# A change to a kernel

A Trainium2 kernel in Tile. Each change is traced through the code before it is run; then its result is given, and at the end why.

## The reference

~~~python
import numpy as np
import jax
import jax.numpy as jnp
def _softmax(x, axis=-1):
    return jax.nn.softmax(x, axis=axis)
def _gelu(x):
    return jax.nn.gelu(x, approximate=True)
def _silu(x):
    return jax.nn.silu(x)
def _sigmoid(x):
    return jax.nn.sigmoid(x)
def _layernorm(x, axis=-1, eps=1e-05):
    m = jnp.mean(x, axis=axis, keepdims=True)
    v = jnp.var(x, axis=axis, keepdims=True)
    return (x - m) / jnp.sqrt(v + eps)
def _scatter_add(tgt, idx, src, axis=0):
    return tgt.at[idx].add(src)
def _segment_sum(src, seg, n):
    return jax.ops.segment_sum(src, seg, n)
kernel_name = 'mk_gnn_preln_d1_gnn_r8_0cdbfd'
def setup_inputs(seed: int=0):
    np.random.seed(seed)
    _w = jnp.asarray
    def _rec_inputs():
        import jax
        import jax.numpy as jnp
        _gk = jax.random.key(seed)
        x = -0.0008691 + 1 * jax.random.normal(jax.random.fold_in(_gk, 1), (6250, 128), jnp.float32)
        _s = jax.random.randint(jax.random.fold_in(_gk, 2), (100000,), 0, 6250, jnp.int32)
        _d = jax.random.randint(jax.random.fold_in(_gk, 3), (100000,), 0, 6250, jnp.int32)
        _loop = jnp.arange(6250, dtype=jnp.int32)
        src = jnp.concatenate([_s, _d, _loop])
        dst = jnp.concatenate([_d, _s, _loop])
        _o = jnp.argsort(dst, stable=True)
        src = src[_o]
        dst = dst[_o]
        return (x, src, dst)
    x, src, dst = _rec_inputs()
    def _L0_gnn_setup():
        import jax, jax.numpy as jnp
        import numpy as np
        N_NODES = 1250
        N_EDGES = 80000
        IN_CH = 128
        OUT_CH = 128
        key = jax.random.key(seed)
        k1, k2, k3, k4 = jax.random.split(key, 4)
        x = jax.random.normal(k1, (N_NODES, IN_CH), dtype=jnp.float32)
        edge_index = jax.random.randint(k2, (2, N_EDGES), 0, N_NODES, dtype=jnp.int64)
        bound = 1.0 / np.sqrt(2 * IN_CH)
        W = jax.random.uniform(k3, (OUT_CH, 2 * IN_CH), dtype=jnp.float32, minval=-bound, maxval=bound)
        b = jax.random.uniform(k4, (OUT_CH,), dtype=jnp.float32, minval=-bound, maxval=bound)
        return {'x': x, 'W': W, 'b': b, 'edge_index': edge_index}
    _L0_gnn_all = _L0_gnn_setup()
    _L0_gnn_in = {k: v for k, v in _L0_gnn_all.items() if k in ('W', 'b')}
    del _L0_gnn_all
    return {'x': x, 'src': src, 'dst': dst, 'L0_gnn_W': _L0_gnn_in['W'], 'L0_gnn_b': _L0_gnn_in['b']}
def reference(x, src, dst, L0_gnn_W, L0_gnn_b):
    import jax
    import jax.numpy as jnp
    def _L0_gnn_ref(x, W, b, edge_index):
        import jax, jax.numpy as jnp
        import numpy as np
        N_NODES = 1250
        N_EDGES = 80000
        IN_CH = 128
        OUT_CH = 128
        src, dst = (edge_index[0], edge_index[1])
        x_i = x[dst]
        x_j = x[src]
        feat = jnp.concatenate([x_i, x_j - x_i], axis=-1)
        msg = feat @ W.T + b
        out = jax.ops.segment_max(msg, dst, num_segments=x.shape[0])
        return jnp.where(jnp.isfinite(out), out, 0.0)
    edge_index = jnp.stack([src, dst])
    h = jnp.maximum(_layernorm(x, axis=-1), 0.0)
    x = x + _L0_gnn_ref(h, L0_gnn_W, L0_gnn_b, edge_index)
    return x
_drawn_inputs = setup_inputs
def setup_inputs(seed=0):
    import zlib
    import numpy as np
    out = dict(_drawn_inputs(seed))
    spreads = {}
    factors = {}
    for name, (base, spread) in spreads.items():
        noise = np.random.default_rng([zlib.crc32(name.encode()), seed]).standard_normal(out[name].shape)
        drawn = base * np.exp(spread * noise) if base else spread * noise
        out[name] = jnp.asarray(drawn.astype(out[name].dtype))
    for name, factor in factors.items():
        out[name] = (out[name] * factor).astype(out[name].dtype)
    return out
~~~

## The kernel

This version passes the check below. Parts that the changes do not touch are left out, as marked.

~~~python
import math
from contextlib import ExitStack
import concourse.bass as bass
import concourse.tile as tile
from concourse import mybir
from concourse.masks import make_identity
F32 = mybir.dt.float32
F32R = mybir.dt.float32r
F16 = mybir.dt.float16
BF16 = mybir.dt.bfloat16
I32 = mybir.dt.int32
I16 = mybir.dt.int16
# ... lines 13 to 15 left out
DRAM = bass.MemoryType.DRAM
P = 128
FMAX = float.fromhex("0x1.fffffep+127")
FMAXR = float.fromhex("0x1.ffep+127")
VMAX = 1.0e30
WMAX = 1.0e30
EPS = 1e-5
MAGIC = 12582912.0
L = 125
LD = 49
WIN = 1792
# ... lines 27 to 33 stand in the diff
MENDK = 64
U = 8
GB = 6
TL = 10
UL = 6
MID = 62
SQ = 64
WN = 14
PB = 12
DB = PB + 13
def divisor_near(n, target, most):
    return min((d for d in range(1, most + 1) if n % d == 0), key=lambda d: abs(d - target))
def gnn_kernel(tc, x, src, dst, W, b, out):
    nc = tc.nc
    N, C = x.shape
    E = src.shape[0]
    Q = N // L
    assert C == P and Q * L == N and Q <= 50 and P * LD >= N and E >= 2 * HWIN and N < 1 << DB - PB
# ... lines 52 to 58 stand in the diff
    deg = E / N
    near = [min(max(round((P * i + P / 2) / deg - WN / 2), 0), LD - WN) for i in range(NBLK)]
    DPARTS = ((0, 4, 172), (4, 8, 208), (8, 12, 236), (12, 16, 264), (16, 20, 300), (20, 24, 336), (24, 28, 368), (28, 32, 400),
              (32, LD, GR + 1))
    V = nc.vector
    G_ = nc.gpsimd
    A_ = nc.scalar
    T_ = nc.tensor
    S_ = nc.sync
    NPAD = P * LD
    def at(ap, offset, pattern):
        return bass.AP(tensor=ap.tensor, offset=ap.offset + offset, ap=pattern)
    def gather(o, table, idx):
        G_.indirect_dma_start(out=o, out_offset=None, in_=table,
                              in_offset=bass.IndirectOffsetOnAxis(ap=idx, axis=0))
    def iota(o, pattern, base, mult):
        G_.iota(o, pattern=pattern, base=base, channel_multiplier=mult, allow_small_or_imprecise_dtypes=True)
    with ExitStack() as ctx:
        const = ctx.enter_context(tc.tile_pool(name="const", bufs=1))
        dram = ctx.enter_context(tc.tile_pool(name="dram", bufs=1, space=DRAM))
# ... lines 79 to 85 stand in the diff
        ident = const.tile([P, P], F32, name="ident")
        wT = const.tile([P, 2 * C], F32, name="wT")
        bb = const.tile([L, C], F32, name="bb")
        eps = const.tile([L, 1], F32, name="eps")
        with ExitStack() as body:
            body.enter_context(tc.manual_schedule())
            keep = body.enter_context(tc.tile_pool(name="keep", bufs=1))
            identb = keep.tile([P, P], BF16, name="identb")
            Bp = keep.tile([L + 1, 2, Q, C], F32R, name="Bp")
            Sel = keep.tile([P, Q, L + 1], F16, name="Sel")
            acc = keep.tile([P, Q * (L + 1)], F32, name="acc")
            X = keep.tile([P, Q * C], F32, name="X")
            IQ = keep.tile([P, Q, NBLK], BF16, name="IQ")
# ... lines 99 to 101 left out
            TQ, TD, TV = (T3[:, i] for i in range(3))
            Vb = [keep.tile([P, 512], F16, name=f"Vb{i}") for i in range(2)]
            zero = keep.tile([P, 512], BF16, name="zero")
            ridx = keep.tile([P, GR], I32, name="ridx")
            slim = keep.tile([P, GR], F32, name="slim")
            lane_dl = keep.tile([P, NS], I32, name="lane_dl")
            badc = keep.tile([P, 32], F32, name="badc")
            ones = keep.tile([P, P], F32, name="ones")
            nbias = keep.tile([P, LD + 1], F32, name="nbias")
            ends = keep.tile([P, LD + 1], F32, name="ends")
# ... lines 112 to 115 left out
            over_ = keep.tile([P, 1], F32, name="over_")
# ... lines 117 to 123 left out
            def gather_group():
                i = state["gathered"]
                state["gathered"] = i + 1
                for j in range(U):
                    k = i * U + j
                    gather(ring(i)[:, j], Bt[:, :], ridx[:, k:k + 1])
            def stream_step():
                k = state["ran"]
                state["ran"] = k + 1
                i, j = divmod(k, U)
                G = ring(i)
                if state["prev"] is not None:
                    V.scalar_tensor_tensor(G[:, j], state["prev"], slim[:, k:k + 1], G[:, j],
                                           op0=ALU.min, op1=ALU.max)
                state["prev"] = G[:, j]
                if k == GR - 1:
                    V.tensor_tensor(mend, mend, G[:, j], ALU.max)
                    S_.dma_start(M_v[:, GR + 1], mend)
                if j == U - 1:
                    S_.dma_start(M_v[:, 1 + i * U:1 + i * U + U], G)
            with ExitStack() as pre:
                pool = pre.enter_context(tc.tile_pool(name="pre", bufs=1))
# ... lines 146 to 152 stand in the diff
                    for p0, p1, o in ((1, 113, STEP - HWIN), (113, P - 1, 113 * STEP - HWIN), (0, 1, 0),
                                      (P - 1, P, E - 2 * HWIN)):
                        e.dma_start(win0[p0:p1, c0:c0 + HWIN], at(dst, o + c0, [[STEP, p1 - p0], [1, HWIN]]))
                w_sb = pool.tile([P, 2 * C], F32, name="w_sb")
                bsrc = pool.tile([33, C], F32, name="bsrc")
                x_l = x.rearrange("(l q) c -> l q c", q=Q)
                Bt_l = Bt[:N].rearrange("(l q) c -> l q c", q=Q)
                XA_l = XA.rearrange("(l q) c -> l q c", q=Q)
                xs = X[:L].rearrange("l (q c) -> l q c", c=C)
                def load_x(q0):
                    for e, (p0, p1) in zip((S_, S_), PARTS):
                        e.dma_start(xs[p0:p1, q0:q0 + GQ], x_l[p0:p1, q0:q0 + GQ])
                load_x(0)
                S_.dma_start(w_sb, W)
                for r in (0, 32):
                    S_.dma_start(bsrc[r:r + 1], at(b, 0, [[C, 1], [1, C]]))
# ... lines 169 to 193 left out
                mrow16 = pool.tile([1, 2, L + 1], F16, name="mrow16")
# ... lines 195 to 206 left out
                KA = pool.tile([P, 64 + WIN], I16, name="KA")
                KB = pool.tile([P, 64 + WIN], I16, name="KB")
                dlc_ = pool.tile([P, 64 + WIN + 2], BF16, name="dlc_")
                dlc = dlc_[:, 64:64 + WIN]
# ... lines 211 to 226 left out
                def make_sel(q0, q1):
                    V.tensor_tensor(Sel[:, q0:q1],
                                    wmask[:, q0:q1].rearrange("k (q o) -> k q o", o=1).to_broadcast([P, q1 - q0, L + 1]),
                                    wrow.rearrange("k (o m) -> k o m", o=1).to_broadcast([P, q1 - q0, L + 1]), ALU.mult)
                make_sel(0, 30)
                warm = pool.tile([P, 1], F32, name="warm")
                A_.activation(warm, nthr2, AF.Sign)
                sums = pool.tile([P, 2], F32, name="sums")
                begin = pool.tile([P, 1], F32, name="begin")
                begin_i = pool.tile([P, 1], I32, name="begin_i")
                eq = [T3[:, i].rearrange("p l b -> p (l b)") for i in range(3)]
                junk = [t[:, 64:].bitcast(BF16) for t in (KA, KB)]
                for i in range(2):
                    A_.activation(junk[i][:, :HWIN], win0[:, i * HWIN:i * HWIN + HWIN], AF.Sign, scale=2.0, bias=nthr2,
                                  accum_out=sums[:, i:i + 1])
                A_.activation(mrow16[:, 0], mrow[:, 0], AF.Square, bias=half)
                A_.activation(mrow[:, 1], mrow[:, 0], AF.Square, scale=2.0, bias=half)
                V.scalar_tensor_tensor(begin, sums[:, 0:1], -0.5, startc, op0=ALU.mult, op1=ALU.add)
                V.scalar_tensor_tensor(begin, sums[:, 1:2], -0.5, begin, op0=ALU.mult, op1=ALU.add)
# ... lines 246 to 253 stand in the diff
                mv = pool.tile([L, Q, 2], F32, name="mv")
                rstd = pool.tile([L, Q], F32, name="rstd")
                nmr = pool.tile([L, Q], F32, name="nmr")
                def moments(q0, q1):
                    for q in range(q0, q1):
                        V.bn_stats(stats[:, q], xs[:, q])
                    for q in range(q0, q1):
                        V.bn_aggr(mv[:, q], stats[:, q])
                def scales(q0, q1):
                    r = rstd[:, q0:q1]
                    A_.activation(r, mv[:, q0:q1, 1], AF.Sqrt, bias=eps)
                    return lambda: inverse(q0, q1)
                def inverse(q0, q1):
                    r = rstd[:, q0:q1]
                    V.reciprocal(r, r)
                    V.scalar_tensor_tensor(nmr[:, q0:q1], mv[:, q0:q1, 0], -1.0, r, op0=ALU.mult, op1=ALU.mult)
# ... lines 270 to 278 left out
                p = ps_m.tile([P, 512], F32, name="pm")
# ... lines 280 to 283 left out
                scales(0, GQ)()
                V.tensor_copy(identb, ident)
                neg = pool.tile([P, P], BF16, name="neg")
                V.tensor_scalar_mul(neg, identb, -100.0)
                negb = pool.tile([P, P], BF16, name="negb")
                V.tensor_scalar_mul(negb, identb, -1.0)
                for r in range(2):
                    S_.dma_start(Bp[L:L + 1, r].bitcast(F32), at(frow, r * C, [list(frow.ap[0]), [0, Q], [1, C]]))
                S_.dma_start(M_v[:, 0], none)
                V.tensor_copy(IQ, row[:, 0, :Q].rearrange("p (q o) -> p q o", o=1).to_broadcast([P, Q, NBLK]))
                V.tensor_copy(IL, row[:, 1, :LD].rearrange("p (q o) -> p q o", o=1).to_broadcast([P, LD, NBLK]))
                for i in range(NBLK):
                    V.tensor_scalar_add(IW[:, :, i], row[:, 1, :WN], float(near[i]))
                V.tensor_scalar(nbias, row[:, 0], -2.0, -1.0, op0=ALU.mult, op1=ALU.add)
                for j, w_ in enumerate((swin, dwin)):
                    S_.dma_start(SC[j:j + 1], w_[:1, :1])
                for q0 in range(GQ, Q, GQ):
# ... lines 301 to 308 stand in the diff
                for t_, all_, last in ((cnt_x, 2 * LD - WIN, 2 * (LASTD + 1) - WIN), (dpad, LD + 1, LD + 2), (body_m, 1, 0)):
                    G_.memset(t_, float(all_))
                    G_.affine_select(out=t_, in_=t_, compare_op=ALU.not_equal, fill=float(last), base=1 - P,
                                     pattern=[[1, 1]], channel_multiplier=1)
                S_.dma_start(at(Bt, N * C, [[C, NPAD - N], [1, C]]), zero[:NPAD - N, :2 * C].bitcast(F32))
                fl = pool.tile([P, 2 * NBLK], F32, name="fl")
                fin_ = big[:, :2 * C]
                def finite(t, n_, m_, c):
                    for v, op, o in ((VMAX, ALU.is_lt, badc[:m_, c:c + 1]), (-VMAX, ALU.is_gt, badc[:m_, c + 1:c + 2])):
                        V.tensor_scalar(fin_[:m_, :n_], t, v, None, op0=op, op1=ALU.add, accum_out=o)
                        V.tensor_scalar(o, o, -1.0, float(n_), op0=ALU.mult, op1=ALU.add)
                def found():
                    V.tensor_tensor(fl[:, :1], sums[:, :1], sums[:, 1:], ALU.add)
                    V.tensor_tensor(fl[:, :1], fl[:, :1], fl[:, :1], ALU.mult)
                    V.tensor_scalar(fl[:, :1], fl[:, :1], float((2 * HWIN - 1) ** 2), None, op0=ALU.is_ge)
                    V.scalar_tensor_tensor(badc[:, 8:9], lane, 1.0, fl[:, :1], op0=ALU.is_ge, op1=ALU.mult)
# ... lines 325 to 329 left out
                def apart():
                    V.tensor_copy(bs[:, :P], spread.pop("p")[:1, :P])
                    V.tensor_tensor(bs[:, P:2 * P - 1], bs[:, 1:P], bs[:, :P - 1], ALU.subtract)
                    V.tensor_scalar(bs[:, 2 * P:3 * P - 1], bs[:, P:2 * P - 1], float(WIN), None, op0=ALU.is_ge, op1=ALU.add,
                                    accum_out=badc[:1, 9:10])
# ... lines 335 to 344 left out
                def scaled(k):
                    for j in range(2):
                        q = 2 * k + j
                        A_.activation(hs[k % 2][:, j], xs[:, q], AF.Relu, scale=rstd[:, q:q + 1], bias=nmr[:, q:q + 1])
                def turn(k):
                    pt = ps_t.tile([P, 2, P], F32, name="pt")
                    for j in range(2):
                        T_.transpose(pt[:, j, :L], hs[k % 2][:, j], ident[:L, :L])
                    A_.copy(hT[k % 2][:, :, :L], pt[:, :, :L])
                def where(k):
                    g, o = divmod(2 * k, GQ)
                    return g % 2, o
                def product(k):
                    pm = steps[k]["pm"] = ps_m.tile([P, 2, 2 * C], F32, name="pm")
                    T_.matmul(pm[:L], bsel, brow.rearrange("k (o c) -> k o c", o=1).to_broadcast([P, 2, 2 * C]),
                              start=True, stop=False)
                    for j in range(2):
                        T_.matmul(pm[:L, j], hT[k % 2][:, j, :L], wT, start=False, stop=j == 1)
                    if k + 1 < NP_:
                        scaled(k + 1)
# ... lines 365 to 370 stand in the diff
                    T_.matmul(pm[:L, :, :C], negI[:L, :L], Bp[:L, 0, 2 * k:2 * k + 2], start=False, stop=True,
                              skip_group_check=True)
                    A_.copy(stage[:, 2 + g, o:o + 2], pm[:L, :, C:])
                    A_.copy(Bp[:L, 1, 2 * k:2 * k + 2], pm[:L, :, :C])
                    if o + 2 == GQ:
                        q0 = 2 * k + 2 - GQ
# ... lines 377 to 382 stand in the diff
                    for _ in range(min(n, len(micro))):
                        micro.pop(0)()
                scaled(0)
                ln(2)
                vm = pool.tile([P, WIN], BF16, name="vm")
                q16 = pool.tile([P, WIN], BF16, name="q16")
                q2 = eq[2].bitcast(I16)
                d16 = pool.tile([P, WIN], I16, name="d16")
                s16 = pool.tile([P, WIN], I16, name="s16")
                sq = swin[:, :WIN]
                A_.activation(big, sq, AF.Identity, scale=1.0 / Q, bias=kbias)
                V.tensor_scalar(d16, dwin, nthr, None, op0=ALU.add)
                V.tensor_scalar(dlc, d16, 0.0, float(LD + 1), op0=ALU.max, op1=ALU.min)
                V.tensor_scalar(vm, big, MAGIC, -(MAGIC + L), op0=ALU.add, op1=ALU.add)
                V.scalar_tensor_tensor(q2, vm, float(-Q), sq, op0=ALU.mult, op1=ALU.add)
                V.scalar_tensor_tensor(KA[:, 64:], dlc, 64.0, q2, op0=ALU.mult, op1=ALU.add)
                A_.activation(s16, sq, AF.Identity, bias=nthr)
                ln(2)
                A_.activation(big, sq, AF.Copy, scale=float(1 << PB))
# ... lines 402 to 407 stand in the diff
                    e = eq[used["n"] % 3]
                    used["n"] += 1
                    def mm():
                        for c0 in range(0, WIN, 512):
                            c1 = min(c0 + 512, WIN)
                            T_.matmul(dup[:, c0:c1], w, e[:, c0:c1], start=first, stop=last)
                    queue.append(mm)
                    return e
                def flush(keep_):
                    while len(queue) > keep_:
                        queue.pop(0)()
                def shift(s, first=False):
                    e = count(identb, first=first)
                    i1 = KB[:, 65 - s:65 - s + WIN] if s % 2 else KA[:, 64 - s:64 - s + WIN]
# ... lines 422 to 428 stand in the diff
                    V.tensor_tensor(e, dlc, dlc_[:, 64 - SH - 1:64 - SH - 1 + WIN], ALU.is_equal)
                    flush(1)
                def outside(v):
                    e = count(neg)
                    V.tensor_scalar(e, dlc, v, None, op0=ALU.is_equal)
                    flush(1)
                def mine():
                    V.tensor_tensor(own, dlc, s16, ALU.is_equal)
                    def mm():
                        for c0 in range(0, WIN, 512):
                            c1 = min(c0 + 512, WIN)
                            T_.matmul(dup[:, c0:c1], neg, own[:, c0:c1], start=False, stop=False)
                    queue.append(mm)
                    flush(1)
                among = {i: [] for i in range(SH + 1)}
# ... lines 444 to 450 stand in the diff
                among[16] += [lambda: finite(w_sb, 2 * C, P, 18), lambda: finite(bsrc[:1], C, 1, 20)]
                among[6] += [apart]
                later = {}
                for q0, at_ in ((GQ, (1, 2, 3, 5)), (2 * GQ, (8, 10, 11, 13)), (3 * GQ, (17, 19, 20, 22)),
                                (4 * GQ, (26, 28, 29, 31))):
                    among[at_[0]].append(lambda a=q0: moments(a, a + GQ // 2))
                    among[at_[1]].append(lambda a=q0: moments(a + GQ // 2, a + GQ))
                    among[at_[2]].append(lambda a=q0: later.__setitem__(a, scales(a, a + GQ)))
                    among[at_[3]].append(lambda a=q0: later[a]())
                for i in range(1, 35):
                    among[i].append(lambda: ln(1))
                for i, lag in enumerate(lags):
                    shift(lag, i == 0)
                    for f in among[i]:
# ... lines 465 to 521 stand in the diff
                        V.tensor_scalar(mask[:, a:z], pk[:, a + s:z + s], 2 << i, None, op0=ALU.bitwise_and)
                        V.copy_predicated(pk[:, a:z], mask[:, a:z], pk[:, a + s:z + s])
                def turned(s, t, h):
                    h0, h1 = h * 32, h * 32 + 32
                    pt = ps_t.tile([P, 32, NBLK], F32, name="ptb", tag="pt")
                    for j in range(NBLK):
# ... lines 528 to 534 stand in the diff
                    p = ps_m.tile([P, 512], F32, name="pm")
                    T_.matmul(p[:, :n], identb, dlc[:, c0:c1], start=True, stop=False)
# ... lines 537 to 555 stand in the diff
                        f()
# ... lines 557 to 575 stand in the diff
                V.tensor_tensor(own_n[:, :2], own_n[:, :2], own_n[:, 2:], ALU.add)
                V.tensor_tensor(own_n[:, :1], own_n[:, :1], own_n[:, 1:2], ALU.add)
                V.tensor_tensor(badc[:, 6:7], own_n[:, :1], cnt_x, ALU.not_equal)
                dl_b = dlc.rearrange("p (b s) -> p b s", s=P)
                V.tensor_tensor(fl[:, :NBLK], dl_b[:, :, 0], IW[:, 0], ALU.is_lt)
                V.tensor_scalar_min(fl[:, NBLK:], dl_b[:, :, P - 1], float(LD))
                V.tensor_tensor(fl[:, NBLK:], fl[:, NBLK:], IW[:, WN - 1], ALU.is_gt)
                V.tensor_reduce(badc[:, 7:8], fl, axis=mybir.AxisListType.X, op=ALU.add)
                V.tensor_tensor(badc[:, 7:8], badc[:, 7:8], body_m, ALU.mult)
# ... lines 585 to 600 stand in the diff
                V.tensor_scalar(mask[:, :GR], sdl, sdl_f, None, op0=ALU.is_equal, op1=ALU.add, accum_out=heads[:, :1])
                V.scalar_tensor_tensor(heads[:, 1:], heads[:, :1], float(P), lane, op0=ALU.mult, op1=ALU.add)
                p = ps_m.tile([P, 512], F32, name="pm")
                T_.matmul(p[:P - 1, :1], ident[:, 1:], heads[:, 1:], start=True, stop=True)
                V.tensor_scalar(badc[:, 5:6], heads[:, :1], float(MENDK), None, op0=ALU.is_gt)
                V.memset(mend_i, 0)
                V.tensor_copy(mend_i[:P - 1], p[:P - 1, :1])
                S_.dma_start(bb, at(b, 0, [[0, L], [1, C]]))
            with ExitStack() as main:
                Rp = main.enter_context(tc.tile_pool(name="Rp", bufs=1))
                R = Rp.tile([P, LD, C], F32, name="R")
                mid = ExitStack()
                hot = mid.enter_context(tc.tile_pool(name="hot", bufs=1))
                ohp = mid.enter_context(tc.tile_pool(name="ohp", bufs=5))
                two = mid.enter_context(tc.tile_pool(name="two", bufs=2))
                ps_z = mid.enter_context(tc.tile_pool(name="ps_z", bufs=3, space=PSUM))
                ps_s = mid.enter_context(tc.tile_pool(name="ps_s", bufs=2, space=PSUM))
# ... lines 618 to 717 left out
                pairs = [(t, i) for t in range(NT) for i in range(0, Q, 2)]
                def one_hots(t, i):
                    n = cols[t]
                    both = []
                    for j in range(2):
                        z = ps_z.tile([P, 512], F32, name="z")
                        oh = ohp.tile([L + 1, TL * LD], F32R, name="oh")
                        T_.matmul(z[:L + 1, :n], Sel[:, i + j], Vb[t % 2][:, :n], start=True, stop=True)
                        A_.activation(oh[:, :n], z[:L + 1, :n], AF.Relu)
                        both.append(oh)
                    return both
# ... lines 729 to 735 stand in the diff
                        d, k1 = to_get.pop(0)
                        gather(R[:, d], M[:(k1 + 1) * P, :], last_e[:, d:d + 1])
                        n += 1
                def more_rows(to):
                    n = 0
                    while len(between) > fill["most"]:
                        between.pop(0)()
                    while True:
                        if state["gathered"] < NG and state["ran"] > (state["gathered"] - GB + 1) * U:
                            gather_group()
                            get_rows(2)
                            if state["gathered"] == MENDK // U + GB + 2:
                                gather(mend, M[:(MENDK + 1) * P, :], mend_i[:, 0:1])
                            continue
                        if state["ran"] < min(to, GR, state["gathered"] * U):
                            if n and between:
                                between.pop(0)()
                            stream_step()
# ... lines 754 to 764 stand in the diff
                    lo, hi = e1[:, :LD], e1[:, 1:]
                    V.tensor_tensor(has, hi, lo, ALU.is_gt)
                    V.tensor_scalar(late, hi, float(GR), None, op0=ALU.is_gt)
                    V.scalar_tensor_tensor(cross, lo, float(GR), late, op0=ALU.is_lt, op1=ALU.mult)
                    V.scalar_tensor_tensor(idx, late, -(GR - 1.0 / P), hi, op0=ALU.mult, op1=ALU.add)
                    V.tensor_scalar(hi, idx, -1.0, GR + 1.0, op0=ALU.mult, op1=ALU.add)
                    V.tensor_tensor(hi, hi, cross, ALU.mult)
                    V.tensor_tensor(idx, idx, hi, ALU.add)
                    V.scalar_tensor_tensor(idx, idx, float(P), has, op0=ALU.mult, op1=ALU.mult)
                    V.tensor_scalar(last_e, idx, lane, None, op0=ALU.add)
                def judge():
                    z = ps_z.tile([P, 512], F32, name="z")
                    T_.matmul(z[:1, :32], ones[:, :1], badc, start=True, stop=True)
                    bsum = two.tile([1, 1], F32, name="bsum", bufs=1)
                    V.tensor_reduce(bsum, z[:1, :32], axis=mybir.AxisListType.X, op=ALU.add)
                    V.tensor_copy(bad, bsum)
                for k, (t, i) in enumerate(pairs):
                    n = cols[t]
                    c0 = tiles[t][0] * LD
                    if i == 0:
                        acc2 = two.tile([P, 2, TL * LD], F32, name="acc2")
# ... lines 786 to 789 left out
                    for j in range(2):
                        for e in range(2):
                            T_.matmul(ps[:, j, :n], Bp[:, e, i + j], oh[j][:, :n], start=e == 0, stop=e == 1)
                    a = acc2[:, :, :n]
                    if i == 0:
                        o = acc[:, c0:c0 + n].rearrange("c (o n) -> c o n", o=1).to_broadcast([P, 2, n])
# ... lines 796 to 813 stand in the diff
                    if t == 4 and i == 0:
                        judge()
                more_rows(GR)
                get_rows(LD)
                xa = X[:, :LD * C].rearrange("p (d c) -> p d c", c=C)
                for d0, d1 in ((0, LASTD), (LASTD, LD)):
                    for p0, p1 in ((0, 112), (112, P if d0 == 0 else P - 1)):
                        S_.dma_start(xa[p0:p1, d0:d1], at(XA, (p0 * LD + d0) * C, [[LD * C, p1 - p0], [1, (d1 - d0) * C]]))
                mid.close()
                ps_f = main.enter_context(tc.tile_pool(name="ps_f", bufs=4, space=PSUM))
# ... lines 824 to 838 left out
        with tc.If(beyond > 0):
            with tc.tile_pool(name="any", bufs=1) as pool, tc.tile_pool(name="any2", bufs=2) as work, \
                    tc.tile_pool(name="ps_a", bufs=2, space=PSUM) as ps_a:
# ... lines 842 to 859 left out
                for n in range(Q):
# ... lines 861 to 864 left out
                    mask = work.tile([L, C], I32, name="mask")
# ... lines 866 to 888 left out
def kernel(**inputs):
# ... lines 890 to 894 left out
    for name in _INS:
        a = np.ascontiguousarray(inputs[name])
        arrays[f"in_{name}"] = a
        args.append(nc.dram_tensor(f"in_{name}", a.shape, mybir.dt.from_np(a.dtype), kind="ExternalInput").ap())
    args.append(nc.dram_tensor("out_x", inputs["x"].shape, F32, kind="ExternalOutput").ap())
# ... lines 900 to 903 left out
~~~

## The check

Each version is built for the chip and then run in the instruction-level simulator with its race detector on. The run must end, and the outputs must be finite and agree with the reference within bounds. A version can fail by a data race, a semaphore race, a deadlock, NaN or inf, wrong values, a read of memory that it has not written, or a refusal by the build. The simulator fills memory that was never written with NaN and refuses most reads of bytes that still belong to an earlier tile. Tile gives a tile its slot at its first write; tiles of one tag take their slots in the order in which the code first writes them, while other ready work may be reordered; a deadlock over slots is found when the kernel is built. The race detector takes semaphore waits and drains, with what follows from them, as order. Queue order serves between TensorE's matmuls and transposes, except in the row-tile case below; on another engine it does not order a compute instruction's write after an earlier compute instruction's read, whatever the distance. It also counts as data races, when nothing orders them, two engines on one PSUM bank and 32-partition quadrant, reads included; two matmuls from different row tiles of one tiling mode into one bank and quadrant; and two Pool instructions in which different Q7 cores both read or both write the same 16 partitions, the cores being counted from each operand's start partition. A wait on an engine's compute instruction covers its earlier compute instructions. Most reads of SBUF or PSUM bytes last written under another tensor's name are refused, padding included.

## Change 1, to the kernel above

~~~diff
--- before.py
+++ after.py
@@ -27,7 +27,7 @@
 NBLK = WIN // P
 HWIN = 1024
 SH = 41
-NS = 488
+NS = 560
 ST = 576
 OV = 136
 GR = 424
@@ -52,7 +52,7 @@
     KROW = 50
     GQ = 10
     NG = GR // U
-    assert GR % U == 0 and GR + OV <= ST and NS <= ST and 2 * WIN <= 1 << PB
+    assert GR % U == 0 and NS == GR + OV and 2 * (WIN + OV) <= 1 << PB
     STEP = round(E * LD / N)
     LASTD = N - (P - 1) * LD
     PARTS = ((0, 112), (112, L))
@@ -79,7 +79,6 @@
         Bt = dram.tile([NPAD, C], F32, name="Bt")
         XA = dram.tile([N, C], F32, name="XA")
         SC = dram.tile([2, 1], I32, name="SC")
-        LT = dram.tile([P * ST, 1], I32, name="LT")
         M = dram.tile([P * (GR + 2), C], F32, name="M")
         M_v = M.rearrange("(k p) c -> p k c", p=P)
         bad = const.tile([1, 1], I32, name="bad")
@@ -146,7 +145,9 @@
                 ps_d = pre.enter_context(tc.tile_pool(name="ps_d", bufs=1, space=PSUM))
                 ps_t = pre.enter_context(tc.tile_pool(name="ps_t", bufs=2, space=PSUM))
                 ps_m = pre.enter_context(tc.tile_pool(name="ps_m", bufs=2, space=PSUM))
-                dup = ps_d.tile([P, WIN], F32, name="dup")
+                dup_ = ps_d.tile([P, 2048], F32, name="dup")
+                dup = dup_[:, :WIN]
+                idle = dup_[:, WIN:]
                 win0 = T3.rearrange("p t b s -> p (t b s)").bitcast(I32)[:, :2 * HWIN]
                 for c0 in (0, HWIN):
                     e = S_ if c0 == 0 else A_
@@ -246,8 +247,10 @@
                 V.tensor_scalar_min(begin, begin, float(E - WIN))
                 V.tensor_copy(begin_i, begin)
                 swin = pool.tile([P, WIN + 8], I32, name="swin")
-                dwin = pool.tile([P, WIN], I32, name="dwin")
-                big = pool.tile([P, WIN], F32, name="big")
+                pk = pool.tile([P, OV + WIN], I32, name="pk")
+                dwin = pk[:, OV:]
+                big_ = pool.tile([P, OV + WIN], F32, name="big")
+                big = big_[:, :WIN]
                 gather(swin[:, :WIN], src.rearrange("(e o) -> e o", o=1), begin_i[:, 0:1])
                 gather(dwin, dst.rearrange("(e o) -> e o", o=1), begin_i[:, 0:1])
                 stats = pool.tile([L, Q, 6], F32, name="stats")
@@ -301,8 +304,17 @@
                     load_x(q0)
                 kk = pool.tile([P, NS], F32, name="kk")
                 iota(kk, [[1, NS]], 1, 0)
-                lrow = pool.tile([1, P], F32, name="lrow")
-                iota(lrow, [[ST, P]], 0, 0)
+                pads = pool.tile([P, OV], F32, name="pads")
+                iota(pads, [[2, OV]], 0, 0)
+                rows = pool.tile([1, 3, P + 2], F32, name="rows")
+                G_.memset(rows, 0.0)
+                first = pool.tile([P, OV], I32, name="first")
+                G_.memset(first, 0)
+                tick_ = pool.tile([P, 32], BF16, name="tick")
+                pos_h = pool.tile([P, 1], F32, name="pos_h")
+                obias = pool.tile([P, 1], F32, name="obias")
+                G_.memset(pos_h, 0.5)
+                G_.memset(obias, -100.5)
                 cnt_x = pool.tile([P, 1], F32, name="cnt_x")
                 dpad = pool.tile([P, 1], F32, name="dpad")
                 body_m = pool.tile([P, 1], F32, name="body_m")
@@ -365,6 +377,8 @@
                     g, o = where(k)
                     A_.copy(Bp[:L, 0, 2 * k:2 * k + 2], pm[:L, :, :C])
                     A_.copy(stage[:, g, o:o + 2], pm[:L, :, :C])
+                def add_x(q0):
+                    G_.dma_start(out=XA_l[:, q0:q0 + GQ], in_=x_l[:, q0:q0 + GQ], accum_op=ALU.add)
                 def remainder(k):
                     pm = steps[k].pop("pm")
                     g, o = where(k)
@@ -377,6 +391,8 @@
                         for to, j in ((Bt_l, g), (XA_l, 2 + g)):
                             for p0, p1 in PARTS:
                                 S_.dma_start(to[p0:p1, q0:q0 + GQ], stage[p0:p1, j])
+                        if q0 + GQ < Q:
+                            add_x(q0)
                 micro = [f for k in range(NP_) for f in (lambda k=k: turn(k), lambda k=k: product(k),
                                                          lambda k=k: remainder(k))]
                 def ln(n):
@@ -402,6 +418,17 @@
                 ln(2)
                 V.tensor_copy(dlc_[:, 64 + WIN:64 + WIN + 1], dpad)
                 V.tensor_scalar_add(q16, q2, float(-Q * L))
+                ticks = {"n": 0}
+                def keep_on(n, first=False):
+                    for i in range(n):
+                        T_.matmul(idle, identb, zero[:, :256], start=first and i == 0, stop=True, skip_group_check=True)
+                def tick(n):
+                    i = ticks["n"]
+                    ticks["n"] = i + 1
+                    V.memset(tick_[:, i:i + 1], 0.0)
+                    T_.matmul(idle[:, :1], identb, tick_[:, i:i + 1], start=False, stop=True, skip_group_check=True)
+                    keep_on(n)
+                keep_on(1, True)
                 queue = []
                 used = {"n": 0}
                 def count(w, first=False, last=False):
@@ -422,7 +449,6 @@
                     V.tensor_tensor(e, KA[:, 64:], i1, ALU.is_equal)
                     flush(1)
                 own = pool.tile([P, WIN], BF16, name="own")
-                pk = dwin
                 lags = list(range(2, SH + 1, 2)) + list(range(1, SH + 1, 2))
                 def far():
                     e = count(identb, last=True)
@@ -444,7 +470,7 @@
                 among[5] += [lambda: A_.copy(KB[:, 64:], KA[:, 63:63 + WIN])]
                 among[10] += [mine]
                 among[12] += [lambda: outside(0.0), lambda: outside(float(LD + 1))]
-                among[15] += [lambda: V.scalar_tensor_tensor(pk, dlc, float(1 << DB), big, op0=ALU.mult, op1=ALU.add)]
+                among[15] += [lambda: V.scalar_tensor_tensor(dwin, dlc, float(1 << DB), big, op0=ALU.mult, op1=ALU.add)]
                 among[4] += [sel_rows]
                 among[6] += [found]
                 among[4] += [spread_begin]
@@ -465,57 +491,60 @@
                         f()
                 far()
                 flush(0)
-                make_sel(30, Q)
                 u = swin
-                pos_h = pool.tile([P, 1], F32, name="pos_h")
                 u_mid = pool.tile([P, 1], F32, name="u_mid")
-                V.memset(u[:, :1], 0)
-                V.memset(pos_h, 0.5)
+                offs = pool.tile([P, 2], F32, name="offs")
+                listed = pool.tile([P, 2], F32, name="listed")
+                nres = pool.tile([P, 1], F32, name="nres")
                 sgn = eq[0]
                 HW = WIN // 2
-                for a in (0, HW):
-                    A_.activation(sgn[:, a:a + HW], dup[:, a:a + HW], AF.Sign, scale=-1.0, bias=pos_h)
-                for r in range(2):
-                    S_.dma_start(Sel[KROW + r:KROW + r + 1],
-                                 at(mrow16, r * (L + 1), [list(mrow16.ap[0]), [0, Q], [1, L + 1]]))
+                val = s16.bitcast(BF16)
                 less = junk[0]
+                for i in range(2):
+                    a = i * HW
+                    A_.activation(sgn[:, a:a + HW], dup[:, a:a + HW], AF.Sign, scale=-1.0, bias=pos_h,
+                                  accum_out=listed[:, i:i + 1])
+                keep_on(20)
+                p = ps_m.tile([P, 512], F32, name="pm")
+                for i in range(2):
+                    T_.matmul(p[:1, :P], listed[:, i:i + 1], ident, start=i == 0, stop=i == 1)
+                make_sel(30, 40)
                 V.tensor_tensor(less[:, 1:], d16[:, 1:], d16[:, :WIN - 1], ALU.is_lt)
                 V.memset(less[:, :1], 0.0)
+                V.tensor_scalar(rows[:, 0, :P], p[:1, :P], -0.5, 0.5 * WIN - GR, op0=ALU.mult, op1=ALU.add)
+                V.tensor_tensor_scan(rows[:, 1, 2:], rows[:, 0, :P], rows[:, 2, :P], 0.0, op0=ALU.add, op1=ALU.max)
+                del p
+                ln(2)
+                p = ps_m.tile([P, 512], F32, name="pm")
+                T_.matmul(p[:, :1], rows[:, 1, 1:P + 1], ones[:1, :1], start=True, stop=True)
+                V.scalar_tensor_tensor(val, dup, 0.0, vm, op0=ALU.is_equal, op1=ALU.mult)
+                V.tensor_copy(over_, p[:, :1])
+                del p
                 ln(6)
+                V.tensor_scalar(offs[:, :1], over_, -2.0, 2.0 * OV, op0=ALU.mult, op1=ALU.add)
+                V.tensor_scalar_mul(offs[:, 1:], over_, 2.0)
+                V.tensor_copy(u[:, :1], offs[:, :1])
+                V.tensor_tensor(nres, listed[:, :1], listed[:, 1:], ALU.add)
+                V.tensor_scalar(nres, nres, -0.5, 0.5 * WIN, op0=ALU.mult, op1=ALU.add)
+                V.tensor_tensor(nres, nres, over_, ALU.add)
                 for a in (0, HW):
                     if a:
                         V.tensor_copy(u_mid, u[:, HW:HW + 1])
                     V.tensor_tensor_scan(u[:, 1 + a:1 + a + HW], sgn[:, a:a + HW], ones[:, :1].to_broadcast([P, HW]),
-                                         u_mid if a else 0.0, op0=ALU.add, op1=ALU.add)
-                V.tensor_tensor(pk, pk, u[:, :WIN], ALU.bitwise_or)
-                nres = pool.tile([P, 1], F32, name="nres")
-                V.tensor_scalar(nres, u[:, WIN:WIN + 1], -0.5, float(WIN), op0=ALU.mult, op1=ALU.add)
-                rows = pool.tile([1, 5, P + 2], F32, name="rows")
-                cols_ = pool.tile([P, 2], I32, name="cols_")
-                def spread_a():
-                    p = ps_m.tile([P, 512], F32, name="pm")
-                    T_.matmul(p[:1, :P], nres, ident, start=True, stop=True)
-                    V.tensor_scalar_add(rows[:, 0, :P], p[:1, :P], -float(GR))
-                    V.memset(rows[:, 1], 0.0)
-                    V.memset(rows[:, 4], 0.0)
-                    V.tensor_tensor_scan(rows[:, 1, 2:], rows[:, 0, :P], rows[:, 4, :P], 0.0, op0=ALU.add, op1=ALU.max)
-                    V.tensor_tensor(rows[:, 2, :P], lrow, rows[:, 1, 1:P + 1], ALU.subtract)
-                    V.scalar_tensor_tensor(rows[:, 3, :P], lrow, float(GR - ST), rows[:, 1, :P], op0=ALU.add,
-                                           op1=ALU.subtract)
-                    V.tensor_scalar_max(rows[:, 3, :P], rows[:, 3, :P], 0.0)
-                def spread_b():
-                    p = ps_m.tile([P, 512], F32, name="pm")
-                    for j, r in enumerate((2, 3, 1)):
-                        o = 1 if r == 1 else 0
-                        T_.matmul(p[:, j:j + 1], rows[:, r, o:o + P], ones[:1, :1], start=True, stop=True)
-                    V.tensor_copy(cols_, p[:, :2])
-                    V.tensor_copy(over_, p[:, 2:3])
-                mask = big.bitcast(I32)
+                                         u_mid if a else offs[:, :1], op0=ALU.add, op1=ALU.add)
+                    if not a:
+                        V.tensor_scalar(pk[:, :OV], pads, offs[:, 1:], 0.0, op0=ALU.subtract, op1=ALU.max)
+                V.tensor_tensor(dwin, dwin, u[:, :WIN], ALU.bitwise_or)
+                make_sel(40, Q)
+                for r in range(2):
+                    S_.dma_start(Sel[KROW + r:KROW + r + 1],
+                                 at(mrow16, r * (L + 1), [list(mrow16.ap[0]), [0, Q], [1, L + 1]]))
+                mask = big_.bitcast(I32)
                 def pass_(i):
                     s = 1 << i
-                    parts = ((0, WIN - s),)
+                    parts = ((0, OV + WIN - s),)
                     if s == 512:
-                        parts = ((0, NS), (1024, min(1024 + NS, WIN - s)))
+                        parts = ((0, NS), (1024, min(1024 + NS, OV + WIN - s)))
                     elif s == 1024:
                         parts = ((0, NS),)
                     for a, z in parts:
@@ -528,7 +557,6 @@
                         T_.matmul(pt[:, :, j], s[:, j * P:(j + 1) * P], identb[:, h0:h1], start=True, stop=True)
                     A_.copy(t[:, h0:h1], pt)
                 own_n = pool.tile([P, 4], F32, name="own_n")
-                obias = pool.tile([P, 1], F32, name="obias")
                 def own_last(j):
                     c0, c1 = j * 512, min(j * 512 + 512, WIN)
                     n = c1 - c0
@@ -537,19 +565,18 @@
                     T_.matmul(p[:, :n], negb, dlc_[:, 65 + c0:65 + c1], start=False, stop=False)
                     T_.matmul(p[:, :n], neg, own[:, c0:c1], start=False, stop=True)
                     A_.activation(junk[1][:, c0:c1], p[:, :n], AF.Sign, scale=-1.0, bias=obias, accum_out=own_n[:, j:j + 1])
-                V.memset(obias, -100.5)
                 rest = {i: [] for i in range(12)}
-                for i in range(9):
-                    rest[i].append(lambda i=i: ln(4 if i < 8 else len(micro)))
-                rest[0].append(spread_a)
-                rest[2].append(spread_b)
+                for i in range(8):
+                    rest[i].append(lambda i=i: ln(4 if i < 7 else len(micro)))
                 for h in range(4):
-                    rest[4 + h].append(lambda h=h: turned(q16, TQ, h))
-                    rest[5 + h].append(lambda h=h: turned(dlc, TD, h))
-                rest[6].append(lambda: own_last(0))
-                rest[7].append(lambda: own_last(1))
-                rest[8].append(lambda: own_last(2))
-                rest[8].append(lambda: own_last(3))
+                    rest[3 + h].append(lambda h=h: turned(q16, TQ, h))
+                    rest[4 + h].append(lambda h=h: turned(dlc, TD, h))
+                    rest[5 + h].append(lambda h=h: turned(val, TV, h))
+                for i, j in ((6, 0), (7, 1), (8, 2), (8, 3)):
+                    rest[i].append(lambda j=j: own_last(j))
+                rest[8].append(lambda: A_.activation(junk[1], less, AF.Copy, accum_out=badc[:, 0:1]))
+                for i in (7, 8, 9, 10):
+                    rest[i].append(lambda: tick(8))
                 for i in range(11):
                     pass_(i)
                     for f in rest[i]:
@@ -557,19 +584,26 @@
                 tail_ = mask[:, :NS]
                 V.tensor_scalar(tail_, kk, nres, float(63 << DB), op0=ALU.is_gt, op1=ALU.mult)
                 V.tensor_tensor(pk[:, :NS], pk[:, :NS], tail_, ALU.bitwise_or)
-                S_.dma_start(LT.rearrange("(p s) o -> p (s o)", p=P), pk[:, :ST])
-                part = u[:, :GR]
-                first = u[:, GR:GR + OV]
-                gather(part, LT[:, :], cols_[:, 0:1])
-                gather(first, LT[:, :], cols_[:, 1:2])
-                val = s16.bitcast(BF16)
-                V.scalar_tensor_tensor(val, dup, 0.0, vm, op0=ALU.is_equal, op1=ALU.mult)
-                for h in range(4):
-                    turned(val, TV, h)
-                A_.activation(junk[1], less, AF.Copy, accum_out=badc[:, 0:1])
+                for p0, p1 in ((1, 113), (113, P)):
+                    S_.dma_start(first[p0:p1], pk[p0 - 1:p1 - 1, GR:GR + OV])
+                part = pk[:, :GR]
                 V.tensor_scalar(lane_dl, pk[:, :NS], DB, None, op0=ALU.logical_shift_right)
-                moved = u[:, GR + OV:GR + 2 * OV]
+                moved = u[:, :OV]
                 V.tensor_scalar(moved, kk[:, :OV], over_, None, op0=ALU.is_le)
+                V.scalar_tensor_tensor(lane_dl[:, :OV], moved, 0.0, lane_dl[:, :OV], op0=ALU.is_equal, op1=ALU.mult)
+                tick(8)
+                V.copy_predicated(part[:, :OV], moved, first)
+                V.tensor_scalar(ridx, part, PB, (1 << DB - PB) - 1, op0=ALU.logical_shift_right, op1=ALU.bitwise_and)
+                for _ in range(GB):
+                    gather_group()
+                add_x(Q - GQ)
+                sdl = u[:, OV:GR + OV]
+                V.tensor_scalar(sdl, part, DB, None, op0=ALU.logical_shift_right)
+                V.scalar_tensor_tensor(sdl[:, :OV], moved, 64.0, sdl[:, :OV], op0=ALU.mult, op1=ALU.add)
+                s = slim[:, 1:]
+                V.tensor_tensor(s, sdl[:, 1:], sdl[:, :GR - 1], ALU.is_equal)
+                V.tensor_scalar(s, s, -0.5, FMAX, op0=ALU.add, op1=ALU.mult)
+                tick(8)
                 V.tensor_scalar(badc[:, 2:3], nres, float(NS), None, op0=ALU.is_gt)
                 V.tensor_scalar(badc[:1, 3:4], rows[:, 1, P + 1:P + 2], 0.0, None, op0=ALU.is_gt)
                 V.tensor_scalar(badc[:, 4:5], over_, float(OV), None, op0=ALU.is_gt)
@@ -585,16 +619,7 @@
                 for v, op, o in ((VMAX, ALU.is_lt, badc[:L, 16:17]), (-VMAX, ALU.is_gt, badc[:L, 17:18])):
                     V.tensor_scalar(fin_[:L, :Q], mv[:, :, 1], v, None, op0=op, op1=ALU.add, accum_out=o)
                     V.tensor_scalar(o, o, -1.0, float(Q), op0=ALU.mult, op1=ALU.add)
-                V.copy_predicated(part[:, :OV], moved, first)
-                V.tensor_scalar(ridx, part, PB, (1 << DB - PB) - 1, op0=ALU.logical_shift_right, op1=ALU.bitwise_and)
-                for _ in range(GB):
-                    gather_group()
-                sdl = u[:, GR + 2 * OV:2 * GR + 2 * OV]
-                V.tensor_scalar(sdl, part, DB, None, op0=ALU.logical_shift_right)
-                V.scalar_tensor_tensor(sdl[:, :OV], moved, 64.0, sdl[:, :OV], op0=ALU.mult, op1=ALU.add)
-                s = slim[:, 1:]
-                V.tensor_tensor(s, sdl[:, 1:], sdl[:, :GR - 1], ALU.is_equal)
-                V.tensor_scalar(s, s, -0.5, FMAX, op0=ALU.add, op1=ALU.mult)
+                tick(8)
                 sdl_f = pool.tile([P, 1], F32, name="sdl_f")
                 heads = pool.tile([P, 2], F32, name="heads")
                 V.tensor_copy(sdl_f, sdl[:, :1])
@@ -729,7 +754,7 @@
                 oh = one_hots(*pairs[0])
                 acc2 = None
                 to_get = [(d, k1) for d0, d1, k1 in DPARTS for d in range(d0, d1)]
-                wait, early = 3, 16
+                wait, early = 3, 12
                 def get_rows(limit):
                     n = 0
                     while to_get and n < limit and state["ran"] >= min(to_get[0][1] + U, GR):
@@ -754,11 +779,11 @@
                             n += 1
                             continue
                         break
+                counted = two.tile([P, max(NS // 2, 5 * LD + 1)], F32, name="counted", bufs=1)
                 def find_ends():
-                    e1 = two.tile([P, LD + 1], F32, name="e1", bufs=1)
-                    w = two.tile([P, 4, LD], F32, name="ew", bufs=1)
-                    V.tensor_scalar(ends, ends, -0.5, 0.5 * NS, op0=ALU.mult, op1=ALU.add)
-                    V.tensor_scalar(e1, ends, over_, None, op0=ALU.add)
+                    e1 = counted[:, :LD + 1]
+                    w = counted[:, LD + 1:5 * LD + 1].rearrange("p (j d) -> p j d", d=LD)
+                    V.tensor_scalar(e1, ends, -0.5, 0.5 * NS, op0=ALU.mult, op1=ALU.add)
                     for j, (d0, d1, k1) in enumerate(DPARTS[:-1]):
                         V.tensor_scalar(badc[:, 24 + j:25 + j], e1[:, d1:d1 + 1], float(k1), None, op0=ALU.is_gt)
                     has, late, cross, idx = (w[:, j] for j in range(4))
@@ -796,18 +821,13 @@
                         V.tensor_tensor(a, ps[:, :, :n], o, ALU.max)
                     else:
                         V.tensor_tensor(a, a, ps[:, :, :n], ALU.max)
-                    if k == 40:
-                        G_.dma_start(out=XA.rearrange("n c -> (n c)").rearrange("(p f) -> p f", p=P),
-                                     in_=x.rearrange("n c -> (n c)").rearrange("(p f) -> p f", p=P), accum_op=ALU.add,
-                                     max_dma_last_dim=5000)
                     more_rows(GR * (k + 1 - wait) // (len(pairs) - wait - early))
                     oh = nxt
                     if i == Q - 2:
                         V.tensor_tensor(acc[:, c0:c0 + n], acc2[:, 0, :n], acc2[:, 1, :n], ALU.max)
                     if t in (1, 2):
                         c = (t - 1) * (Q // 2) + i // 2
-                        dump = two.tile([P, NS], BF16, name="dump", bufs=1)
-                        A_.activation(dump, lane_dl, AF.Sign, scale=2.0, bias=nbias[:, c:c + 1],
+                        A_.activation(counted.bitcast(BF16)[:, :NS], lane_dl, AF.Sign, scale=2.0, bias=nbias[:, c:c + 1],
                                       accum_out=ends[:, c:c + 1])
                     if t == 3 and i == 0:
                         find_ends()
~~~

### Trace

1. The diff in order.
- `NS` 488→560, with a new assert.
- `LT` is dropped from DRAM.
- `dup` becomes `dup_[:, :1792]`, and `idle` is columns 1792–2047 of the same PSUM tile.
- `dwin` becomes `pk[:, 136:]`, and `big` a slice of `big_`.
- New Pool-written constants are `pads`, `rows`, `first`, `pos_h` and `obias`.
- `add_x` splits the accumulating DMA into five column groups.
- `keep_on`/`tick` are filler matmuls.
- Carries are computed before compaction, `pass_` is widened, and an SBUF-to-SBUF DMA into `first` replaces the `LT` round trip.
- `val`/`TV` move earlier, and `lane_dl` is zeroed under `moved`.
- `early` goes 16→12, and `counted` replaces `e1`, `ew` and `dump`.

2. Asserts and PSUM size. 424+136=560, and 2·(1792+136)=3856≤4096. `dup_` is 8192 bytes, four banks; 1792 columns already took four. With two `ps_t` and two `ps_m` banks the total stays eight.

3. Do the filler matmuls spoil `dup`, since `idle` shares bank 3 with `dup` columns 1536–1791? `keep_on(1, True)` runs before the first `count`, so its `start` clears only bits that do not matter yet. The first lag's matmul on 1536:1792 has `start=first` and clears the whole bank again. No idle matmul is issued inside that group. Afterwards `keep_on(20)` and `tick` use `start=False`: the Trainium skill's PSUM page says such a matmul overwrites where the bit is clear and adds where it is set. The new operands are `zero` and a memset column, and only idle columns are touched. `dup` keeps its counts.

4. Bank conflicts: `keep_on(20)` follows two ACT Sign reads of `dup`, the second over columns 896–1791 (banks 1–3), and DVE then reads `dup` for `val`. All are accesses to one tile, and Tile orders any same-bank pair of two engines within a tensor. The ticks come later and fall under the same rule. `zero` is filled in lines left out; the printed DMA reads only 22 of its partitions, so the full fill is not shown.

5. Carry arithmetic. `sgn` is +1 where the count is not positive, −1 otherwise, so with K positive entries the sum is 1792−2K. `rows[:,0]` = −0.5·sum+896−424 = K−424. The scan writes `rows[:,1,2:]`, 128 elements, with max against zeroed `rows[:,2]`. `over_` takes indices 1..128: partition 0 reads index 1, which the memset set to 0; partition 1 reads index 2, max(K0−424,0); partition 127 reads index 128. Index 129 is the final overflow test. `nres`=896−0.5·sum+`over_`=K+`over_`, which fits the new `NS`.

6. Compaction with `over_`=5. Pads are max(2k−10,0): k=0..5 have shift 0, k=6 has shift 1, k=135 has shift 130, so pads from 5 onward all aim at slot 5. The first window entry is at 136 with initial `offs`=272−10=262, shift 131, also slot 5. This is the collision pattern unlisted entries already have: a later arrival replaces it. A listed entry after z unlisted ones goes from 136+i to 5+i−z. The largest shift field is 3856, covered by bits 1..11 in eleven passes.

7. Pass bounds. Ordinary passes use (0,1928−s). At s=512 they are (0,560) and (1024,min(1584,1416)), reading up to 1928. At s=1024, (0,560) reads 1024..1583. `mask` has 1928 columns and each range is written just before its read. `pk[:, :136]` is written from `pads` and the rest by gather and then `dwin`; nothing is unwritten.

8. Does the packed word survive? `dwin` holds dlc·2^25+src·4096, a multiple of 4096 below 2^31 that fp32 represents. `u` stays below 4096, so the OR does not cross fields. Tail slots with kk>`nres` receive lane 63.

9. Transfer between partitions. `first[p]` receives `pk[p-1, 424:560]` in two DMAs, p=1..112 and 113..127; row 0 keeps Pool's zeros and its `moved` is all false. The predicated copy later writes columns 0–135, disjoint from what the DMA reads, and waits on the DMA through `first`. `lane_dl` is taken before that copy. Slots below `over_` hold lane 0, so counting `lane_dl<=c` now includes them; this replaces the old `+ over_`. `e1` = 280−0.5·sum is the same quantity as before.

10. Aliases. `moved`=u[:, :136] and `sdl`=u[:,136:560] start after `u` was merged into `dwin`. `sgn` is `eq[0]`, which is `TQ`: both scans precede the passes, and `turned(q16,TQ,0)` comes in pass 3. `val` overwrites `s16` after `mine` read it in `among[10]`. `junk[1]` receives the `less` copy in `rest[8]`, after the four `own_last` calls. `TV` is `eq[2]`, drained by `flush(0)`.

11. Slots of `pm`. At the new allocations at most one `pm` is held between `product` and `remainder`; `p` is the second, and `del p` precedes each `ln`. Two slots suffice. Micro steps: 75 in all; 6+34 before, then 2+6, then the last 27 by `rest[6]`, so all are issued before `gather_group` reads `Bt`.

12. `add_x`. Groups 0,10,20,30 are issued after their two stage DMAs, and 40 after the gathers; each covers 125 rows by 10 by 128, together all of `XA`. Does the accumulate race the plain write? The Trainium skill's DMA page says only a completion semaphore orders them. `XA` is a Tile DRAM tile, so the overlapping write makes Pool wait on it, and the final reads wait likewise. Its Pool waits lead only to earlier-coded work, so no cycle forms.

13. `counted`: 280 words hold 560 bf16, and `e1` plus `w` need 50+196=246. Same tile, so ACT writes and DVE's later reuse are ordered. `w` parts are written before use. `early`=12 slightly slows the stream and only moves its finish toward the end.

14. Space. Net growth in `pre` and `keep` is between one and two KiB; the total cannot be formed from the printed lines.

15. Forecast: nothing fails. The riskiest access is `idle` sharing a bank with `dup`; `start=first` after `keep_on(1, True)` and Tile's same-bank ordering close it. Residual doubt is the unseen SBUF total and the fill of `zero`.

Verdict before the run: it passes the check (chance of passing: 77 in 100).

### Result

The version passed the check.

## Why change 1 passed

A near version produced NaN or inf:

~~~text
NonfiniteError: unnamed has 48128 nonfinite elements, 76.73469387755102%
~~~

From that version to this one:

~~~diff
--- before.py
+++ after.py
@@ -509,7 +509,4 @@
                 for i in range(2):
                     T_.matmul(p[:1, :P], listed[:, i:i + 1], ident, start=i == 0, stop=i == 1)
-                for r in range(2):
-                    S_.dma_start(Sel[KROW + r:KROW + r + 1],
-                                 at(mrow16, r * (L + 1), [list(mrow16.ap[0]), [0, Q], [1, L + 1]]))
                 make_sel(30, 40)
                 V.tensor_tensor(less[:, 1:], d16[:, 1:], d16[:, :WIN - 1], ALU.is_lt)
@@ -540,4 +537,7 @@
                 V.tensor_tensor(dwin, dwin, u[:, :WIN], ALU.bitwise_or)
                 make_sel(40, Q)
+                for r in range(2):
+                    S_.dma_start(Sel[KROW + r:KROW + r + 1],
+                                 at(mrow16, r * (L + 1), [list(mrow16.ap[0]), [0, Q], [1, L + 1]]))
                 mask = big_.bitcast(I32)
                 def pass_(i):
~~~

`make_sel(q0, q1)` writes `Sel[:, q0:q1]` on all 128 partitions, rows `KROW` = 50 and 51 included. Those two rows must end with the `mrow16` data, which the `S_.dma_start(Sel[KROW + r:KROW + r + 1], ...)` pair spreads over all `Q` = 50 selectors. The change splits `make_sel(30, Q)` into `make_sel(30, 40)` and `make_sel(40, Q)`, so the place of the pair is what could most easily break. Here it comes after `make_sel(40, Q)`, the last such call, and Tile orders the overlapping writes in code order.

In the near version the pair preceded both calls, so they overwrote rows 50 and 51 for q = 30 to 49; only q = 0 to 29 kept the terms. `oh` is the Relu of a product with `Sel`. With those terms lost it is likely no longer a one-hot, and its product with `Bp`, whose row `L` comes from `frow`, likely overflows. The message names no tensor, but 48128 / 0.7673 gives 62720 = 128 · 490, the size of `ps[:, j, :n]` for a full tile; 48128 is 128 · 376. The old kernel also issued the pair after `make_sel(30, Q)`. The deciding rule is from the code: the last write to a shared row stays.

On a chip. No chip run of this version is shown, and a pass in the simulator leaves that open.

The trace in hindsight. The pass was foreseen, but no step looked at the order of `make_sel` and the `Sel` row transfers, where the near version broke; step 1 does not list that move. Steps 3 and 4 on `idle` and steps 5 to 9 on the carries close other real risks. One figure is slightly off: step 6's 3856 is the bound of `u` at column `WIN`, which is not merged; the largest field merged from `u[:, :WIN]` is 3854, and the conclusion stands. Step 4 left the fill of `zero` open and step 14 the SBUF total, both on left-out lines; the build and run settle both for the simulator.

To carry over. When a full-partition producer is split into several calls around a transfer that patches some of its rows, check that the patch still comes after the last call covering those rows.
